# Relabelled adjacency and feature row layout, fewer and larger loads split across the sync and scalar DMA queues

A Trainium2 kernel in raw Bass, reviewed for correctness before it was run.

## The reference

~~~python
import numpy as np
import jax
import jax.numpy as jnp
def _softmax(x, axis=-1):
    return jax.nn.softmax(x, axis=axis)
def _gelu(x):
    return jax.nn.gelu(x, approximate=True)
def _silu(x):
    return jax.nn.silu(x)
def _sigmoid(x):
    return jax.nn.sigmoid(x)
def _layernorm(x, axis=-1, eps=1e-05):
    m = jnp.mean(x, axis=axis, keepdims=True)
    v = jnp.var(x, axis=axis, keepdims=True)
    return (x - m) / jnp.sqrt(v + eps)
def _scatter_add(tgt, idx, src, axis=0):
    return tgt.at[idx].add(src)
def _segment_sum(src, seg, n):
    return jax.ops.segment_sum(src, seg, n)
kernel_name = 'mk_adj_preln_d1_adj_r2_d2340b'
def setup_inputs(seed: int=0):
    np.random.seed(seed)
    _w = jnp.asarray
    def _rec_inputs():
        import jax
        import jax.numpy as jnp
        _gk = jax.random.key(seed)
        x = -0.0005207 + 1.001 * jax.random.normal(jax.random.fold_in(_gk, 1), (8192, 128), jnp.float32)
        _a = jax.random.bernoulli(jax.random.fold_in(_gk, 2), 0.000244141, (8192, 8192))
        _a = jnp.logical_or(_a, jnp.swapaxes(_a, -1, -2))
        _a = jnp.logical_or(_a, jnp.eye(8192, dtype=bool))
        _af = _a.astype(jnp.float32)
        _af = _af * jax.random.uniform(jax.random.fold_in(_gk, 3), (8192, 8192), jnp.float32, 0.05, 1)
        adj = _af
        return (x, adj)
    x, adj = _rec_inputs()
    def _L0_gnn_setup():
        import jax, jax.numpy as jnp
        import numpy as np
        N = 4096
        D_IN = 128
        D_OUT = 128
        key = jax.random.key(seed)
        k1, k2, k3 = jax.random.split(key, 3)
        x = jax.random.normal(k1, (N, D_IN), dtype=jnp.float32)
        adj = jax.random.uniform(k2, (N, N), dtype=jnp.float32)
        W = jax.random.normal(k3, (D_OUT, D_IN), dtype=jnp.float32) * (1.0 / np.sqrt(D_IN))
        return {'x': x, 'adj': adj, 'W': W}
    _L0_gnn_all = _L0_gnn_setup()
    _L0_gnn_in = {k: v for k, v in _L0_gnn_all.items() if k in ('W',)}
    del _L0_gnn_all
    return {'x': x, 'adj': adj, 'L0_gnn_W': _L0_gnn_in['W']}
def reference(x, adj, L0_gnn_W):
    import jax
    import jax.numpy as jnp
    def _L0_gnn_ref(x, adj, W):
        import jax, jax.numpy as jnp
        import numpy as np
        N = 4096
        D_IN = 128
        D_OUT = 128
        A_hat = adj + jnp.eye(adj.shape[0], dtype=adj.dtype)
        d_inv_sqrt = jnp.sum(A_hat, axis=1) ** (-0.5)
        A_norm = d_inv_sqrt[:, None] * A_hat * d_inv_sqrt[None, :]
        support = x @ W.T
        out = A_norm @ support
        return jax.nn.relu(out)
    h = jnp.maximum(_layernorm(x, axis=-1), 0.0)
    x = x + _L0_gnn_ref(h, adj, L0_gnn_W)
    return x
_drawn_inputs = setup_inputs
def setup_inputs(seed=0):
    import zlib
    import numpy as np
    out = dict(_drawn_inputs(seed))
    spreads = {}
    factors = {}
    for name, (base, spread) in spreads.items():
        noise = np.random.default_rng([zlib.crc32(name.encode()), seed]).standard_normal(out[name].shape)
        drawn = base * np.exp(spread * noise) if base else spread * noise
        out[name] = jnp.asarray(drawn.astype(out[name].dtype))
    for name, factor in factors.items():
        out[name] = (out[name] * factor).astype(out[name].dtype)
    return out
~~~

## The kernel before

This version passed the check below.

~~~python
import concourse.bass as bass
from concourse import mybir
from contextlib import ExitStack
F32 = mybir.dt.float32
F32R = mybir.dt.float32r
ALU = mybir.AluOpType
ACT = mybir.ActivationFunctionType
AX = mybir.AxisListType
def gnn_kernel(nc: bass.Bass, x: bass.AP, adj: bass.AP, w: bass.AP, out: bass.AP):
    P = 128
    N, D = x.shape
    B = 4
    Q = P // B
    G = 512
    NB = N // G
    NT = N // P
    R = G // P
    C = G // Q
    CELL = N // B // NB
    BAND = 2
    MOST = 4
    SLOTS = 2
    TURNS = 2
    BANKS = 5
    DVE_C = 5
    FIRST = 4
    JUNKS = 4
    XC = 4
    TX = NT // XC
    EPS = 1e-5
    CHAIN_X = 6
    adj_v = adj.rearrange("(bb u cc q) (b j) -> u b q bb cc j", bb=B, u=NB, cc=R, q=Q, b=B)
    x_v = x.rearrange("(b t r) f -> b r t f", b=B, t=NT, r=Q)
    out_v = out.rearrange("(b t r) f -> b r t f", b=B, t=NT, r=Q)
    def split(first, end):
        n = end - first
        k = -(-n // MOST)
        return [(first + n * i // k, n * (i + 1) // k - n * i // k) for i in range(k)] if n > 0 else []
    landing = []
    far, left, again = {}, {}, {}
    for u in range(NB):
        cells = NB - 1 - u - BAND
        far[u] = []
        per = 0 if cells <= 0 else min(R, MOST * C * CELL // (B * CELL * cells))
        for c0 in range(0, R if per else 0, per or 1):
            far[u].append(len(landing))
            landing.append(("far", u, c0, min(per, R - c0), cells))
        left[u] = []
        for v, n in split(0, u):
            left[u].append(len(landing))
            landing.append(("left", u, v, n, 0))
    for u in range(NB):
        again[u] = []
        for v, n in split(u + BAND + 1, NB):
            again[u].append(len(landing))
            landing.append(("again", u, v, n, 0))
    def transfers(m):
        kind, u, a, n, cells = landing[m]
        return n * B if kind == "far" else B * B
    landed = [16 * sum(transfers(k) for k in range(m % SLOTS, m + 1, SLOTS)) for m in range(len(landing))]
    by_act = [sum(landing[k][0] != "again" for k in range(m + 1)) for m in range(len(landing))]
    by_dve = [sum(landing[k][0] == "left" for k in range(m + 1)) for m in range(len(landing))]
    order, began, column_at, stripe_at = [], {}, {}, {}
    def column(s):
        column_at[s] = len(order)
        for i in range(max(0, s - BAND), s + 1):
            order.append((i, s, None))
    for s in range(NB):
        stripe_at[s] = len(order)
        own = [(s, v, m) for m in left[s] for v in range(landing[m][2], landing[m][2] + landing[m][3])]
        before = 0 if NB - 1 - s - BAND > 4 else min(FIRST, max(0, s - 1))
        order += own[:before]
        if s > 0:
            column(s - 1)
        order += own[before:]
    stripe_at[NB] = len(order)
    rest = [(u, v, m) for u in range(NB) for m in again[u] for v in range(landing[m][2], landing[m][2] + landing[m][3])]
    order += rest[:FIRST]
    column(NB - 1)
    order += rest[FIRST:]
    place = {(u, v): n for n, (u, v, m) in enumerate(order)}
    FAR_ROWS = NB - 1 - BAND
    def group(u, v):
        return u if v <= u + BAND else NB + u
    first_of, last_of = {}, {}
    for n, (u, v, m) in enumerate(order):
        g = group(u, v)
        first_of.setdefault(g, n)
        last_of[g] = n
    finals = [u for u in range(FAR_ROWS, NB)] + list(range(FAR_ROWS))
    ctx = ExitStack()
    with ctx:
        def sb(name, shape, dt=F32):
            return ctx.enter_context(nc.sbuf_tensor(name, shape, dt))
        def pb(name, shape):
            return ctx.enter_context(nc.psum_tensor(name, shape, F32))
        def sem(name):
            return ctx.enter_context(nc.semaphore(name))
        ident = sb("ident", [P, P])
        fold = sb("fold", [P, P])
        own_mask = sb("own_mask", [P, R, B])
        w_sb = sb("w_sb", [D, D])
        wT = sb("wT", [D, D])
        support = sb("support", [P, NT, D])
        acc = sb("acc", [D, FAR_ROWS, G])
        slot = [sb(f"slot{i}", [P, MOST * C * CELL]) for i in range(SLOTS)]
        near = [sb(f"near{i}", [P, C, 2 * CELL]) for i in range(2)]
        third = [sb(f"third{i}", [P, C, CELL]) for i in range(3)]
        adjT = [sb(f"adjT{i}", [P, R, G]) for i in range(TURNS)]
        junk = [sb(f"junk{i}", [P, G], mybir.dt.bfloat16) for i in range(JUNKS)]
        PIECES = max(len(left[u]) for u in range(NB)) + 2
        part = [sb(f"part{i}", [P, PIECES, C]) for i in range(2)]
        folded = sb("folded", [P, C])
        parts_of = [sb(f"parts_of{i}", [P, R, B + 2]) for i in range(2)]
        total = sb("total", [P, R])
        power = sb("power", [P, TX])
        dinv = sb("dinv", [P, NT])
        stats = sb("stats", [P, NT, 6])
        mean = sb("mean", [P, NT])
        gap = sb("gap", [P, NT])
        var = sb("var", [P, NT])
        rstd = sb("rstd", [P, NT])
        shift = sb("shift", [P, NT])
        h = [acc[:, i, :].rearrange("p (r d) -> p r d", d=D) for i in range(2)]
        hT = [acc[:, 2 + i, :] for i in range(2)]
        last_a = near[0][:].rearrange("p c j -> p (c j)")
        fin = [last_a[:, i * G:(i + 1) * G] for i in range(2)]
        y = [last_a[:, (2 + i) * G:(3 + i) * G].rearrange("p (r d) -> p r d", d=D) for i in range(2)]
        xin = [last_a[:, (4 + i) * G:(5 + i) * G].rearrange("p (r d) -> p r d", d=D) for i in range(2)]
        o = [last_a[:, (6 + i) * G:(7 + i) * G].rearrange("p (r d) -> p r d", d=D) for i in range(2)]
        bank = [pb(f"bank{i}", [P, G]) for i in range(BANKS)]
        pre = [pb(f"pre{i}", [P, G]) for i in range(2)]
        sums_bank = pb("sums_bank", [P, C])
        hT_bank, sup_bank = (bank[0], bank[1]), (bank[2], bank[3])
        ld_w, ident_ok, wT_ps, wT_ok = sem("ld_w"), sem("ident_ok"), sem("wT_ps"), sem("wT_ok")
        ld_x = [sem(f"ld_x{i}") for i in range(XC)]
        ld_slot = [sem(f"ld_slot{i}") for i in range(SLOTS)]
        ld_near = [sem(f"ld_near{i}") for i in range(2)]
        ld_third = [sem(f"ld_third{i}") for i in range(3)]
        stats_chain, stats_ok, var_ok, rstd_ok = sem("stats_chain"), sem("stats_ok"), sem("var_ok"), sem("rstd_ok")
        h_ok, hT_ps, hT_ok, sup_ps, sup_ok = sem("h_ok"), sem("hT_ps"), sem("hT_ok"), sem("sup_ps"), sem("sup_ok")
        act_freed, dve_freed = sem("act_freed"), sem("dve_freed")
        act_sums, dve_sums, junk_done = sem("act_sums"), sem("dve_sums"), sem("junk_done")
        folded_ok, sums_ps, masked_ok, total_ok, root_ok = (
            sem("folded_ok"), sem("sums_ps"), sem("masked_ok"), sem("total_ok"), sem("root_ok"))
        s_ready = sem("s_ready")
        t_done, used, kept_acc = sem("t_done"), sem("used"), sem("kept_acc")
        fin_ok, back_done, y_sum, y_ok, o_ok = sem("fin_ok"), sem("back_done"), sem("y_sum"), sem("y_ok"), sem("o_ok")
        ld_xin = [sem(f"ld_xin{i}") for i in range(2)]
        st_out = [sem(f"st_out{i}") for i in range(2)]
        block = ctx.enter_context(nc.Block())
        def piece(m):
            n = landing[m][3]
            return slot[m % SLOTS][:, :C * n * CELL].rearrange("p (c j) -> p c j", c=C)
        def far_block(m):
            kind, u, c0, n, cells = landing[m]
            return slot[m % SLOTS][:, :n * B * cells * CELL].rearrange("p (c k) -> p c k", c=n)
        def kept(u, v):
            if v <= u + 1:
                return near[u % 2][:, :, (v - u) * CELL:(v - u + 1) * CELL]
            return third[u % 3][:]
        def kept_cells(u):
            return min(BAND + 1, NB - u)
        @block.sync
        def _(sp):
            def load_left(m):
                kind, u, v, n, _ = landing[m]
                to = piece(m)
                for b in (0, 2, 1, 3):
                    for bb in range(B):
                        sp.dma_start(to[b * Q:(b + 1) * Q, bb * R:(bb + 1) * R, :],
                                     adj_v[u, b, :, bb, :, v * CELL:(v + n) * CELL]).then_inc(ld_slot[m % SLOTS], 16)
            def load_far(m):
                kind, u, c0, n, cells = landing[m]
                to = far_block(m).rearrange("p c (b j) -> p c b j", b=B)
                rows = adj_v.rearrange("u b q bb cc j -> u bb cc q b j")
                for bb in (0, 2, 1, 3):
                    for c in range(n):
                        sp.dma_start(to[bb * Q:(bb + 1) * Q, c, :, :],
                                     rows[u, bb, c0 + c, :, :, (NB - cells) * CELL:]).then_inc(ld_slot[m % SLOTS], 16)
            def slot_free(m):
                if m >= SLOTS:
                    kind, u, v, n, _ = landing[m - SLOTS]
                    if kind == "again":
                        sp.wait_ge(t_done, place[u, v + n - 1] + 1)
                    else:
                        sp.wait_ge(act_freed, by_act[m - SLOTS])
                    if kind == "left":
                        sp.wait_ge(dve_freed, by_dve[m - SLOTS])
            def load_kept(u):
                n = min(2, NB - u)
                if u >= 2:
                    sp.wait_ge(t_done, place[u - 2, u - 1] + 1)
                for b in (0, 2, 1, 3):
                    for bb in range(B):
                        sp.dma_start(near[u % 2][b * Q:(b + 1) * Q, bb * R:(bb + 1) * R, :n * CELL],
                                     adj_v[u, b, :, bb, :, u * CELL:(u + n) * CELL]).then_inc(ld_near[u % 2], 16)
                if u + BAND < NB:
                    if u >= 3:
                        sp.wait_ge(t_done, place[u - 3, u - 1] + 1)
                    for b in (0, 2, 1, 3):
                        for bb in range(B):
                            sp.dma_start(third[u % 3][b * Q:(b + 1) * Q, bb * R:(bb + 1) * R, :],
                                         adj_v[u, b, :, bb, :, (u + 2) * CELL:(u + 3) * CELL]).then_inc(ld_third[u % 3], 16)
            def load_xin(n):
                u = finals[n]
                for b in range(B):
                    sp.dma_start(xin[n % 2][b * Q:(b + 1) * Q, :, :],
                                 x_v[b, :, u * R:(u + 1) * R, :]).then_inc(ld_xin[n % 2], 16)
            def store(n):
                u = finals[n]
                sp.wait_ge(o_ok, n + 1)
                for b in range(B):
                    sp.dma_start(out_v[b, :, u * R:(u + 1) * R, :],
                                 o[n % 2][b * Q:(b + 1) * Q, :, :]).then_inc(st_out[n % 2], 16)
                if n + 2 < NB:
                    load_xin(n + 2)
            sp.dma_start(w_sb[:], w).then_inc(ld_w, 16)
            for q in range(XC):
                for b in (0, 2, 1, 3):
                    sp.dma_start(support[b * Q:(b + 1) * Q, q * TX:(q + 1) * TX, :],
                                 x_v[b, :, q * TX:(q + 1) * TX, :]).then_inc(ld_x[q], 16)
            for u in range(NB):
                for m in far[u]:
                    slot_free(m)
                    load_far(m)
                for m in left[u]:
                    slot_free(m)
                    load_left(m)
                load_kept(u)
            stored = 0
            for u in range(FAR_ROWS):
                for m in again[u]:
                    slot_free(m)
                    load_left(m)
                if u == 0:
                    sp.wait_ge(t_done, column_at[NB - 1] + BAND + 1)
                    load_xin(0)
                    load_xin(1)
                elif u >= 2:
                    done = NB - FAR_ROWS + u - 1
                    while stored < done:
                        store(stored)
                        stored += 1
            while stored < NB:
                store(stored)
                stored += 1
            for c in range(2):
                sp.wait_ge(st_out[c], 16 * B * NB // 2)
        @block.gpsimd
        def _(pool):
            nc.gpsimd.memset(ident[:], 0.0).then_inc(ident_ok, 1)
            nc.gpsimd.memset(fold[:], 0.0).then_inc(ident_ok, 1)
            nc.gpsimd.memset(own_mask[:], 0.0).then_inc(ident_ok, 1)
            pool.wait_ge(ident_ok, 3)
            nc.gpsimd.affine_select(out=ident[:], in_=ident[:], compare_op=ALU.not_equal, fill=1.0, base=0,
                                    pattern=[[-1, P]], channel_multiplier=1).then_inc(ident_ok, 1)
            for k in range(-(B - 1), B):
                pool.wait_ge(ident_ok, 4 + k + B - 1)
                nc.gpsimd.affine_select(out=fold[:], in_=fold[:], compare_op=ALU.not_equal, fill=1.0, base=k * Q,
                                        pattern=[[-1, P]], channel_multiplier=1).then_inc(ident_ok, 1)
            for b in range(B):
                pool.wait_ge(ident_ok, 11 + b)
                nc.gpsimd.memset(own_mask[b * Q:(b + 1) * Q, :, b:b + 1], 1.0).then_inc(ident_ok, 1)
            pool.wait_ge(ident_ok, 15)
            for i in range(2):
                nc.gpsimd.memset(parts_of[i][:], 1.0).then_inc(ident_ok, 1)
            nc.gpsimd.memset(power[:], -0.5).then_inc(ident_ok, 1)
            pool.wait_ge(ident_ok, 18)
            for q in range(XC):
                pool.wait_ge(var_ok, q + 1)
                ts = slice(q * TX, (q + 1) * TX)
                nc.gpsimd.tensor_tensor(rstd[:, ts], var[:, ts], power[:], ALU.pow).then_inc(rstd_ok, 1)
                pool.wait_ge(rstd_ok, q + 1)
                nc.gpsimd.tensor_tensor(shift[:, ts], mean[:, ts], rstd[:, ts], ALU.mult).then_inc(stats_ok, 1)
            for u in range(NB):
                pool.wait_ge(total_ok, u + 1)
                nc.gpsimd.tensor_tensor(dinv[:, u * R:(u + 1) * R], total[:], power[:, :R], ALU.pow).then_inc(root_ok, 1)
            for n in range(NB):
                pool.wait_ge(ld_xin[n % 2], 16 * B * (n // 2 + 1))
                if n >= 2:
                    pool.wait_ge(st_out[n % 2], 16 * B * (n // 2))
                pool.wait_ge(y_ok, n + 1)
                nc.gpsimd.tensor_tensor(o[n % 2], y[n % 2], xin[n % 2], ALU.add).then_inc(o_ok, 1)
        @block.tensor
        def _(pe):
            pe.wait_ge(ident_ok, 18)
            pe.wait_ge(ld_w, 16)
            nc.tensor.transpose(pre[0][:, :D], w_sb[:], ident[:]).then_inc(wT_ps, 1)
            def h_transpose(b):
                pe.wait_ge(h_ok, R * (b + 1))
                for r in range(R):
                    ins = nc.tensor.transpose(hT_bank[b % 2][:, r * P:(r + 1) * P], h[b % 2][:, r, :], ident[:])
                ins.then_inc(hT_ps, 1)
            def h_product(b):
                pe.wait_ge(hT_ok, b + 1)
                if b >= 2:
                    pe.wait_ge(sup_ok, b - 1)
                for r in range(R):
                    ins = nc.tensor.matmul(sup_bank[b % 2][:, r * D:(r + 1) * D], hT[b % 2][:, r * P:(r + 1) * P], wT[:],
                                           start=True, stop=True)
                ins.then_inc(sup_ps, 1)
            pe.wait_ge(wT_ok, 1)
            h_transpose(0)
            for b in range(NB):
                if b + 1 < NB:
                    h_transpose(b + 1)
                h_product(b)
            def fold_sums(u):
                pe.wait_ge(folded_ok, u + 1)
                nc.tensor.matmul(sums_bank[:], fold[:], folded[:], start=True, stop=True).then_inc(sums_ps, 1)
            def rows_back(n):
                pe.wait_ge(fin_ok, n + 1)
                if n >= 2:
                    pe.wait_ge(y_sum, n - 1)
                for r in range(R):
                    ins = nc.tensor.transpose(pre[n % 2][:, r * P:(r + 1) * P], fin[n % 2][:, r * P:(r + 1) * P], ident[:])
                ins.then_inc(back_done, 1)
            def product(n):
                u, v, m = order[n]
                g = group(u, v)
                pe.wait_ge(t_done, n + 1)
                pe.wait_ge(s_ready, v + 1)
                if n == first_of[g] and g >= BANKS:
                    if g - BANKS < FAR_ROWS:
                        pe.wait_ge(kept_acc, g - BANKS + 1)
                    else:
                        pe.wait_ge(fin_ok, g - BANKS - FAR_ROWS + 1)
                for r in range(R):
                    ins = nc.tensor.matmul(bank[g % BANKS][:], support[:, v * R + r, :], adjT[n % TURNS][:, r, :],
                                           start=(n == first_of[g] and r == 0), stop=(n == last_of[g] and r == R - 1))
                ins.then_inc(used, 1)
            back = 0
            for s in range(NB + 1):
                end = stripe_at[s + 1] if s < NB else len(order)
                early = stripe_at[s] if s == 0 else min(column_at[s - 1], stripe_at[s] + 1)
                for n in range(stripe_at[s], early):
                    product(n)
                if s > 0:
                    fold_sums(s - 1)
                for n in range(early, end):
                    product(n)
                    if back < NB and n >= 4 + last_of[finals[back] if back < NB - FAR_ROWS else NB + finals[back]]:
                        rows_back(back)
                        back += 1
            while back < NB:
                rows_back(back)
                back += 1
        @block.scalar
        def _(act):
            def layernorm(b):
                act.wait_ge(stats_ok, b // (TX // R) + 1)
                if b >= 2:
                    act.wait_ge(hT_ps, b - 1)
                for r in range(R):
                    t = b * R + r
                    nc.scalar.activation(h[b % 2][:, r, :], support[:, t, :], ACT.Relu, bias=shift[:, t:t + 1],
                                         scale=rstd[:, t:t + 1]).then_inc(h_ok, 1)
            def far_sums(m):
                kind, u, c0, n, cells = landing[m]
                act.wait_ge(ld_slot[m % SLOTS], landed[m])
                for c in range(n):
                    ins = nc.scalar.activation(far_block(m)[:, c, :], far_block(m)[:, c, :], ACT.Copy,
                                               accum_out=parts_of[u % 2][:, c0 + c, B + 1:B + 2])
                ins.then_inc(act_freed, 1)
            def late_sums(cells, u, k, before):
                n = cells.shape[2]
                for c in range(DVE_C, C):
                    at = before * (C - DVE_C) + c - DVE_C
                    if at >= JUNKS:
                        act.wait_ge(junk_done, at - JUNKS + 1)
                    nc.scalar.activation(junk[at % JUNKS][:, :n], cells[:, c, :], ACT.Copy,
                                         accum_out=part[u % 2][:, k, c:c + 1]).then_inc(junk_done, 1)
            def left_sums(m, k, before):
                act.wait_ge(ld_slot[m % SLOTS], landed[m])
                late_sums(piece(m), landing[m][1], k, before)
                act.wait_ge(junk_done, (before + 1) * (C - DVE_C))
                act.sem_inc(act_freed, 1)
            def keep(u):
                act.wait_ge(used, last_of[u] + 1)
                nc.scalar.activation(acc[:, u, :], bank[u % BANKS][:], ACT.Copy).then_inc(kept_acc, 1)
            def relu(n):
                act.wait_ge(y_sum, n + 1)
                for r in range(R):
                    t = finals[n] * R + r
                    ins = nc.scalar.activation(y[n % 2][:, r, :], y[n % 2][:, r, :], ACT.Relu, scale=dinv[:, t:t + 1])
                ins.then_inc(y_ok, 1)
            act.wait_ge(ident_ok, 18)
            summed = 0
            for s in range(NB):
                if s >= 2:
                    act.wait_ge(total_ok, s - 1)
                if s == 0:
                    for b in range(NB):
                        layernorm(b)
                        if b % 4 == 3:
                            far_sums(far[0][b // 4])
                else:
                    for m in far[s]:
                        far_sums(m)
                for k, m in enumerate(left[s]):
                    left_sums(m, k, summed)
                    summed += 1
                act.wait_ge(ld_near[s % 2], 16 * B * B * (s // 2 + 1))
                late_sums(near[s % 2][:, :, :min(2, NB - s) * CELL], s, len(left[s]), summed)
                summed += 1
                act.wait_ge(junk_done, summed * (C - DVE_C))
                act.sem_inc(act_sums, 1)
                if s >= BAND + 1:
                    keep(s - BAND - 1)
            for n in range(NB):
                relu(n)
        @block.vector
        def _(dve):
            def row_statistics(q):
                dve.wait_ge(ld_x[q], 16 * B)
                for t in range(q * TX, (q + 1) * TX):
                    ins = nc.vector.bn_stats(stats[:, t, :], support[:, t, :])
                ins.then_inc(stats_chain, 1)
            def statistics(q):
                ts = slice(q * TX, (q + 1) * TX)
                done = q * CHAIN_X
                dve.wait_ge(stats_chain, done + 1)
                even, odd = stats[:, ts, 0:3], stats[:, ts, 3:6]
                nc.vector.tensor_tensor(mean[:, ts], even[:, :, 1], odd[:, :, 1], ALU.add).then_inc(stats_chain, 1)
                nc.vector.tensor_tensor(gap[:, ts], even[:, :, 1], odd[:, :, 1], ALU.subtract).then_inc(stats_chain, 1)
                nc.vector.tensor_tensor(var[:, ts], even[:, :, 2], odd[:, :, 2], ALU.add).then_inc(stats_chain, 1)
                dve.wait_ge(stats_chain, done + 3)
                nc.vector.tensor_scalar(mean[:, ts], mean[:, ts], -0.5, None, ALU.mult)
                nc.vector.scalar_tensor_tensor(out=gap[:, ts], in0=gap[:, ts], scalar=D / 4, in1=gap[:, ts],
                                               op0=ALU.mult, op1=ALU.mult).then_inc(stats_chain, 1)
                dve.wait_ge(stats_chain, done + 5)
                nc.vector.tensor_tensor(var[:, ts], var[:, ts], gap[:, ts], ALU.add).then_inc(stats_chain, 1)
                dve.wait_ge(stats_chain, done + CHAIN_X)
                nc.vector.tensor_scalar(var[:, ts], var[:, ts], 1 / D, EPS, ALU.mult, ALU.add).then_inc(var_ok, 1)
            def hT_out(b):
                dve.wait_ge(hT_ps, b + 1)
                if b >= 2:
                    dve.wait_ge(sup_ps, b - 1)
                nc.vector.tensor_copy(hT[b % 2], hT_bank[b % 2][:]).then_inc(hT_ok, 1)
            def support_out(b):
                dve.wait_ge(sup_ps, b + 1)
                nc.vector.tensor_copy(support[:, b * R:(b + 1) * R, :].rearrange("p a f -> p (a f)"),
                                      sup_bank[b % 2][:]).then_inc(sup_ok, 1)
            def early_sums(cells, u, k, most):
                return nc.vector.tensor_reduce(part[u % 2][:, k, :most], cells[:, :most, :], AX.X, ALU.add)
            def transposes(n):
                u, v, m = order[n]
                if n >= TURNS:
                    dve.wait_ge(used, n - TURNS + 1)
                if m is None:
                    cells = kept(u, v)
                else:
                    dve.wait_ge(ld_slot[m % SLOTS], landed[m])
                    off = (v - landing[m][2]) * CELL
                    cells = piece(m)[:, :, off:off + CELL]
                nc.vector.transpose(adjT[n % TURNS][:].rearrange("p t (c i) -> p t c i", i=Q),
                                    cells.rearrange("p c (t r) -> p t c r", r=Q)).then_inc(t_done, 1)
                if m is not None and v == landing[m][2] + landing[m][3] - 1:
                    if landing[m][0] == "left":
                        early_sums(piece(m), u, left[u].index(m), DVE_C).then_inc(dve_freed, 1)
            def kept_sums(u):
                n = min(2, NB - u)
                dve.wait_ge(ld_near[u % 2], 16 * B * B * (u // 2 + 1))
                ins = early_sums(near[u % 2][:, :, :n * CELL], u, len(left[u]), DVE_C)
                if u + BAND < NB:
                    dve.wait_ge(ld_third[u % 3], 16 * B * B * (u // 3 + 1))
                    ins = early_sums(third[u % 3], u, len(left[u]) + 1, C)
                ins.then_inc(dve_sums, 1)
            def fold_parts(u):
                count = len(left[u]) + (2 if u + BAND < NB else 1)
                dve.wait_ge(act_sums, u + 1)
                dve.wait_ge(dve_sums, u + 1)
                nc.vector.tensor_reduce(folded[:], part[u % 2][:, :count, :].rearrange("p k c -> p c k"),
                                        AX.X, ALU.add).then_inc(folded_ok, 1)
            def totals(u):
                dve.wait_ge(sums_ps, u + 1)
                nc.vector.tensor_tensor(parts_of[u % 2][:, :, :B], sums_bank[:].rearrange("p (b c) -> p c b", b=B),
                                        own_mask[:], ALU.mult).then_inc(masked_ok, 1)
                dve.wait_ge(masked_ok, u + 1)
                nc.vector.tensor_reduce(total[:], parts_of[u % 2][:, :, :B + (2 if far[u] else 1)],
                                        AX.X, ALU.add).then_inc(total_ok, 1)
            def scale_support(u):
                dve.wait_ge(root_ok, u + 1)
                for r in range(R):
                    t = u * R + r
                    ins = nc.vector.tensor_scalar(support[:, t, :], support[:, t, :], dinv[:, t:t + 1], None, ALU.mult)
                ins.then_inc(s_ready, 1)
            def by_quarter(block):
                return block.rearrange("p (b c q) -> p b c q", b=B, c=R)
            def finish(n):
                u = finals[n]
                to = fin[n % 2].rearrange("p (c b q) -> p b c q", b=B, c=R)
                if n == 0:
                    dve.wait_ge(t_done, column_at[NB - 1] + BAND + 1)
                if n >= 2:
                    dve.wait_ge(back_done, n - 1)
                if n < NB - FAR_ROWS:
                    dve.wait_ge(used, last_of[u] + 1)
                    nc.vector.tensor_copy(to, by_quarter(bank[u % BANKS][:])).then_inc(fin_ok, 1)
                else:
                    dve.wait_ge(used, last_of[NB + u] + 1)
                    dve.wait_ge(kept_acc, u + 1)
                    nc.vector.tensor_tensor(to, by_quarter(bank[(NB + u) % BANKS][:]), by_quarter(acc[:, u, :]),
                                            ALU.add).then_inc(fin_ok, 1)
            def combine(n):
                u = finals[n]
                dve.wait_ge(back_done, n + 1)
                if n >= 2:
                    dve.wait_ge(o_ok, n - 1)
                nc.vector.tensor_tensor(y[n % 2], pre[n % 2][:].rearrange("p (r d) -> p r d", d=D),
                                        support[:, u * R:(u + 1) * R, :], ALU.add).then_inc(y_sum, 1)
            dve.wait_ge(wT_ps, 1)
            nc.vector.tensor_copy(wT[:], pre[0][:, :D]).then_inc(wT_ok, 1)
            for q in range(XC):
                row_statistics(q)
                statistics(q)
            for b in range(NB):
                hT_out(b)
                if b > 0:
                    support_out(b - 1)
            support_out(NB - 1)
            dve.wait_ge(ident_ok, 18)
            finished = combined = 0
            for s in range(NB + 1):
                end = stripe_at[s + 1] if s < NB else len(order)
                lead = 0 if s == 0 else column_at[s - 1] - stripe_at[s]
                steps = [min(1, lead), min(2, lead), min(4, lead)]
                for n in range(stripe_at[s], end + 1):
                    at = n - stripe_at[s]
                    if s > 0:
                        if at == steps[0]:
                            fold_parts(s - 1)
                        if at == steps[1]:
                            totals(s - 1)
                        if at == steps[2]:
                            scale_support(s - 1)
                    if n < end:
                        transposes(n)
                    if s == NB and n < end:
                        if combined < finished and n >= 4 + last_of[group_of_final(finals, combined, NB, FAR_ROWS)] + 1:
                            combine(combined)
                            combined += 1
                        if finished < NB and n >= 2 + last_of[group_of_final(finals, finished, NB, FAR_ROWS)]:
                            finish(finished)
                            finished += 1
                if s < NB:
                    kept_sums(s)
            while combined < NB:
                if finished < NB:
                    finish(finished)
                    finished += 1
                combine(combined)
                combined += 1
def group_of_final(finals, n, stripes, far_rows):
    return finals[n] if n < stripes - far_rows else stripes + finals[n]
_INS = ['x', 'adj', 'L0_gnn_W']
_OUTS = [((8192, 128), 'float32')]
def kernel(**inputs):
    import numpy as _np
    import concourse.bacc as _bacc
    from concourse import mybir as _mybir
    from concourse.bass_utils import run_bass_kernel_spmd as _run
    nc = _bacc.Bacc("TRN2", target_bir_lowering=False, num_devices=1)
    arrays, args = {}, []
    for name in _INS:
        a = _np.ascontiguousarray(inputs[name])
        arrays[f"in_{name}_dram"] = a
        args.append(nc.dram_tensor(f"in_{name}_dram", a.shape, _mybir.dt.from_np(a.dtype), kind="ExternalInput").ap())
    for i, (shape, dtype) in enumerate(_OUTS):
        dt = _mybir.dt.from_np(_np.dtype(dtype))
        args.append(nc.dram_tensor(f"out_{i}_dram", shape, dt, kind="ExternalOutput").ap())
    gnn_kernel(nc, *args)
    r = _run(nc, [arrays], core_ids=[0])
    got = tuple(r.results[0][f"out_{i}_dram"] for i in range(len(_OUTS)))
    return got[0]
~~~

## The change

The change renumbers rows and columns inside each 128-row cell as (r t), so that one DMA per partition quarter can bring in a whole adjacency piece instead of four. The loads are shared between the SP and ACT queues, each taking two quarters. The transposes, row sums and final stores follow the new order, which also removes the permuting copy in `finish`. The aim is less DMA issue overhead and better use of both hardware queues.

~~~diff
--- before.py
+++ after.py
@@ -28,11 +28,12 @@
     XC = 4
     TX = NT // XC
     EPS = 1e-5
     CHAIN_X = 6
-    adj_v = adj.rearrange("(bb u cc q) (b j) -> u b q bb cc j", bb=B, u=NB, cc=R, q=Q, b=B)
-    x_v = x.rearrange("(b t r) f -> b r t f", b=B, t=NT, r=Q)
-    out_v = out.rearrange("(b t r) f -> b r t f", b=B, t=NT, r=Q)
+    adj_v = adj.rearrange("(bb u r) (b j) -> u b r bb j", bb=B, u=NB, b=B)
+    adj_far = adj.rearrange("(bb u r) (b j) -> u bb r b j", bb=B, u=NB, b=B)
+    x_v = x.rearrange("(b u r t) f -> b r u (t f)", b=B, u=NB, r=Q)
+    out_v = out.rearrange("(b u r t) f -> b u r (t f)", b=B, u=NB, r=Q)
     def split(first, end):
         n = end - first
         k = -(-n // MOST)
         return [(first + n * i // k, n * (i + 1) // k - n * i // k) for i in range(k)] if n > 0 else []
@@ -40,12 +41,12 @@
     far, left, again = {}, {}, {}
     for u in range(NB):
         cells = NB - 1 - u - BAND
         far[u] = []
-        per = 0 if cells <= 0 else min(R, MOST * C * CELL // (B * CELL * cells))
-        for c0 in range(0, R if per else 0, per or 1):
+        per = 0 if cells <= 0 else min(B, MOST * C // (R * cells))
+        for b0 in range(0, B if per else 0, per or 1):
             far[u].append(len(landing))
-            landing.append(("far", u, c0, min(per, R - c0), cells))
+            landing.append(("far", u, b0, min(per, B - b0), cells))
         left[u] = []
         for v, n in split(0, u):
             left[u].append(len(landing))
             landing.append(("left", u, v, n, 0))
@@ -53,12 +54,9 @@
         again[u] = []
         for v, n in split(u + BAND + 1, NB):
             again[u].append(len(landing))
             landing.append(("again", u, v, n, 0))
-    def transfers(m):
-        kind, u, a, n, cells = landing[m]
-        return n * B if kind == "far" else B * B
-    landed = [16 * sum(transfers(k) for k in range(m % SLOTS, m + 1, SLOTS)) for m in range(len(landing))]
+    landed = [16 * B * (m // SLOTS + 1) for m in range(len(landing))]
     by_act = [sum(landing[k][0] != "again" for k in range(m + 1)) for m in range(len(landing))]
     by_dve = [sum(landing[k][0] == "left" for k in range(m + 1)) for m in range(len(landing))]
     order, began, column_at, stripe_at = [], {}, {}, {}
     def column(s):
@@ -87,8 +85,12 @@
         g = group(u, v)
         first_of.setdefault(g, n)
         last_of[g] = n
     finals = [u for u in range(FAR_ROWS, NB)] + list(range(FAR_ROWS))
+    def last_final(n):
+        return last_of[finals[n] if n < NB - FAR_ROWS else NB + finals[n]]
+    def combined_at(n):
+        return last_final(n) + 5
     ctx = ExitStack()
     with ctx:
         def sb(name, shape, dt=F32):
             return ctx.enter_context(nc.sbuf_tensor(name, shape, dt))
@@ -110,9 +112,9 @@
         junk = [sb(f"junk{i}", [P, G], mybir.dt.bfloat16) for i in range(JUNKS)]
         PIECES = max(len(left[u]) for u in range(NB)) + 2
         part = [sb(f"part{i}", [P, PIECES, C]) for i in range(2)]
         folded = sb("folded", [P, C])
-        parts_of = [sb(f"parts_of{i}", [P, R, B + 2]) for i in range(2)]
+        parts_of = [sb(f"parts_of{i}", [P, R, 2 * B + 1]) for i in range(2)]
         total = sb("total", [P, R])
         power = sb("power", [P, TX])
         dinv = sb("dinv", [P, NT])
         stats = sb("stats", [P, NT, 6])
@@ -152,88 +154,82 @@
         def piece(m):
             n = landing[m][3]
             return slot[m % SLOTS][:, :C * n * CELL].rearrange("p (c j) -> p c j", c=C)
         def far_block(m):
-            kind, u, c0, n, cells = landing[m]
-            return slot[m % SLOTS][:, :n * B * cells * CELL].rearrange("p (c k) -> p c k", c=n)
+            kind, u, b0, n, cells = landing[m]
+            return slot[m % SLOTS][:, :R * n * cells * CELL].rearrange("p (c k) -> p c k", c=R)
         def kept(u, v):
             if v <= u + 1:
                 return near[u % 2][:, :, (v - u) * CELL:(v - u + 1) * CELL]
             return third[u % 3][:]
         def kept_cells(u):
             return min(BAND + 1, NB - u)
+        def load_cells(queue, quarters, m):
+            kind, u, v, n, _ = landing[m]
+            for b in quarters:
+                queue.dma_start(piece(m)[b * Q:(b + 1) * Q, :, :],
+                                adj_v[u, b, :, :, v * CELL:(v + n) * CELL]).then_inc(ld_slot[m % SLOTS], 16)
+        def load_far(queue, quarters, m):
+            kind, u, b0, n, cells = landing[m]
+            to = far_block(m).rearrange("p c (b j) -> p (c b) j", b=n)
+            for bb in quarters:
+                queue.dma_start(to[bb * Q:(bb + 1) * Q, :, :],
+                                adj_far[u, bb, :, b0:b0 + n, (NB - cells) * CELL:]).then_inc(ld_slot[m % SLOTS], 16)
+        def load_piece(queue, quarters, m):
+            if m >= SLOTS:
+                kind, u, v, n, _ = landing[m - SLOTS]
+                if kind == "again":
+                    queue.wait_ge(t_done, place[u, v + n - 1] + 1)
+                else:
+                    queue.wait_ge(act_freed, by_act[m - SLOTS])
+                if kind == "left":
+                    queue.wait_ge(dve_freed, by_dve[m - SLOTS])
+            if landing[m][0] == "far":
+                load_far(queue, quarters, m)
+            else:
+                load_cells(queue, quarters, m)
+        def load_kept(queue, quarters, u):
+            n = min(2, NB - u)
+            if u >= 2:
+                queue.wait_ge(t_done, place[u - 2, u - 1] + 1)
+            for b in quarters:
+                queue.dma_start(near[u % 2][b * Q:(b + 1) * Q, :, :n * CELL],
+                                adj_v[u, b, :, :, u * CELL:(u + n) * CELL]).then_inc(ld_near[u % 2], 16)
+            if u + BAND < NB:
+                if u >= 3:
+                    queue.wait_ge(t_done, place[u - 3, u - 1] + 1)
+                for b in quarters:
+                    queue.dma_start(third[u % 3][b * Q:(b + 1) * Q, :, :],
+                                    adj_v[u, b, :, :, (u + 2) * CELL:(u + 3) * CELL]).then_inc(ld_third[u % 3], 16)
+        last_piece = {(far[u] + left[u])[-1]: u for u in range(NB)}
         @block.sync
         def _(sp):
-            def load_left(m):
-                kind, u, v, n, _ = landing[m]
-                to = piece(m)
-                for b in (0, 2, 1, 3):
-                    for bb in range(B):
-                        sp.dma_start(to[b * Q:(b + 1) * Q, bb * R:(bb + 1) * R, :],
-                                     adj_v[u, b, :, bb, :, v * CELL:(v + n) * CELL]).then_inc(ld_slot[m % SLOTS], 16)
-            def load_far(m):
-                kind, u, c0, n, cells = landing[m]
-                to = far_block(m).rearrange("p c (b j) -> p c b j", b=B)
-                rows = adj_v.rearrange("u b q bb cc j -> u bb cc q b j")
-                for bb in (0, 2, 1, 3):
-                    for c in range(n):
-                        sp.dma_start(to[bb * Q:(bb + 1) * Q, c, :, :],
-                                     rows[u, bb, c0 + c, :, :, (NB - cells) * CELL:]).then_inc(ld_slot[m % SLOTS], 16)
-            def slot_free(m):
-                if m >= SLOTS:
-                    kind, u, v, n, _ = landing[m - SLOTS]
-                    if kind == "again":
-                        sp.wait_ge(t_done, place[u, v + n - 1] + 1)
-                    else:
-                        sp.wait_ge(act_freed, by_act[m - SLOTS])
-                    if kind == "left":
-                        sp.wait_ge(dve_freed, by_dve[m - SLOTS])
-            def load_kept(u):
-                n = min(2, NB - u)
-                if u >= 2:
-                    sp.wait_ge(t_done, place[u - 2, u - 1] + 1)
-                for b in (0, 2, 1, 3):
-                    for bb in range(B):
-                        sp.dma_start(near[u % 2][b * Q:(b + 1) * Q, bb * R:(bb + 1) * R, :n * CELL],
-                                     adj_v[u, b, :, bb, :, u * CELL:(u + n) * CELL]).then_inc(ld_near[u % 2], 16)
-                if u + BAND < NB:
-                    if u >= 3:
-                        sp.wait_ge(t_done, place[u - 3, u - 1] + 1)
-                    for b in (0, 2, 1, 3):
-                        for bb in range(B):
-                            sp.dma_start(third[u % 3][b * Q:(b + 1) * Q, bb * R:(bb + 1) * R, :],
-                                         adj_v[u, b, :, bb, :, (u + 2) * CELL:(u + 3) * CELL]).then_inc(ld_third[u % 3], 16)
             def load_xin(n):
                 u = finals[n]
                 for b in range(B):
                     sp.dma_start(xin[n % 2][b * Q:(b + 1) * Q, :, :],
-                                 x_v[b, :, u * R:(u + 1) * R, :]).then_inc(ld_xin[n % 2], 16)
+                                 x_v[b, :, u, :]).then_inc(ld_xin[n % 2], 16)
             def store(n):
                 u = finals[n]
                 sp.wait_ge(o_ok, n + 1)
                 for b in range(B):
-                    sp.dma_start(out_v[b, :, u * R:(u + 1) * R, :],
+                    sp.dma_start(out_v[b, u, :, :],
                                  o[n % 2][b * Q:(b + 1) * Q, :, :]).then_inc(st_out[n % 2], 16)
                 if n + 2 < NB:
                     load_xin(n + 2)
             sp.dma_start(w_sb[:], w).then_inc(ld_w, 16)
             for q in range(XC):
-                for b in (0, 2, 1, 3):
+                for b in (0, 1):
                     sp.dma_start(support[b * Q:(b + 1) * Q, q * TX:(q + 1) * TX, :],
-                                 x_v[b, :, q * TX:(q + 1) * TX, :]).then_inc(ld_x[q], 16)
-            for u in range(NB):
-                for m in far[u]:
-                    slot_free(m)
-                    load_far(m)
-                for m in left[u]:
-                    slot_free(m)
-                    load_left(m)
-                load_kept(u)
+                                 x_v[b, :, q * TX // R:(q + 1) * TX // R, :]).then_inc(ld_x[q], 16)
+            for m in range(again[0][0]):
+                load_piece(sp, (0, 1), m)
+                if m in last_piece:
+                    load_kept(sp, (0, 1), last_piece[m])
             stored = 0
             for u in range(FAR_ROWS):
                 for m in again[u]:
-                    slot_free(m)
-                    load_left(m)
+                    load_piece(sp, (0, 1), m)
                 if u == 0:
                     sp.wait_ge(t_done, column_at[NB - 1] + BAND + 1)
                     load_xin(0)
                     load_xin(1)
@@ -339,9 +335,9 @@
                 if s > 0:
                     fold_sums(s - 1)
                 for n in range(early, end):
                     product(n)
-                    if back < NB and n >= 4 + last_of[finals[back] if back < NB - FAR_ROWS else NB + finals[back]]:
+                    if back < NB and n >= 4 + last_final(back):
                         rows_back(back)
                         back += 1
             while back < NB:
                 rows_back(back)
@@ -355,15 +351,20 @@
                 for r in range(R):
                     t = b * R + r
                     nc.scalar.activation(h[b % 2][:, r, :], support[:, t, :], ACT.Relu, bias=shift[:, t:t + 1],
                                          scale=rstd[:, t:t + 1]).then_inc(h_ok, 1)
-            def far_sums(m):
-                kind, u, c0, n, cells = landing[m]
+            def next_piece(m):
+                load_piece(act, (2, 3), m + SLOTS)
+                if m + SLOTS in last_piece:
+                    load_kept(act, (2, 3), last_piece[m + SLOTS])
+            def far_sums(m, k):
+                u = landing[m][1]
                 act.wait_ge(ld_slot[m % SLOTS], landed[m])
-                for c in range(n):
+                for c in range(R):
                     ins = nc.scalar.activation(far_block(m)[:, c, :], far_block(m)[:, c, :], ACT.Copy,
-                                               accum_out=parts_of[u % 2][:, c0 + c, B + 1:B + 2])
+                                               accum_out=parts_of[u % 2][:, c, B + 1 + k:B + 2 + k])
                 ins.then_inc(act_freed, 1)
+                next_piece(m)
             def late_sums(cells, u, k, before):
                 n = cells.shape[2]
                 for c in range(DVE_C, C):
                     at = before * (C - DVE_C) + c - DVE_C
@@ -375,8 +376,9 @@
                 act.wait_ge(ld_slot[m % SLOTS], landed[m])
                 late_sums(piece(m), landing[m][1], k, before)
                 act.wait_ge(junk_done, (before + 1) * (C - DVE_C))
                 act.sem_inc(act_freed, 1)
+                next_piece(m)
             def keep(u):
                 act.wait_ge(used, last_of[u] + 1)
                 nc.scalar.activation(acc[:, u, :], bank[u % BANKS][:], ACT.Copy).then_inc(kept_acc, 1)
             def relu(n):
@@ -384,8 +386,14 @@
                 for r in range(R):
                     t = finals[n] * R + r
                     ins = nc.scalar.activation(y[n % 2][:, r, :], y[n % 2][:, r, :], ACT.Relu, scale=dinv[:, t:t + 1])
                 ins.then_inc(y_ok, 1)
+            for q in range(XC):
+                for b in (2, 3):
+                    act.dma_start(support[b * Q:(b + 1) * Q, q * TX:(q + 1) * TX, :],
+                                  x_v[b, :, q * TX // R:(q + 1) * TX // R, :]).then_inc(ld_x[q], 16)
+            for m in range(SLOTS):
+                load_piece(act, (2, 3), m)
             act.wait_ge(ident_ok, 18)
             summed = 0
             for s in range(NB):
                 if s >= 2:
@@ -393,12 +401,12 @@
                 if s == 0:
                     for b in range(NB):
                         layernorm(b)
                         if b % 4 == 3:
-                            far_sums(far[0][b // 4])
+                            far_sums(far[0][b // 4], b // 4)
                 else:
-                    for m in far[s]:
-                        far_sums(m)
+                    for k, m in enumerate(far[s]):
+                        far_sums(m, k)
                 for k, m in enumerate(left[s]):
                     left_sums(m, k, summed)
                     summed += 1
                 act.wait_ge(ld_near[s % 2], 16 * B * B * (s // 2 + 1))
@@ -407,10 +415,18 @@
                 act.wait_ge(junk_done, summed * (C - DVE_C))
                 act.sem_inc(act_sums, 1)
                 if s >= BAND + 1:
                     keep(s - BAND - 1)
-            for n in range(NB):
-                relu(n)
+            rectified = 0
+            for m in range(again[0][0] + SLOTS, len(landing)):
+                kind, u, v, n, _ = landing[m - SLOTS]
+                while rectified < NB and combined_at(rectified) < place[u, v + n - 1]:
+                    relu(rectified)
+                    rectified += 1
+                load_piece(act, (2, 3), m)
+            while rectified < NB:
+                relu(rectified)
+                rectified += 1
         @block.vector
         def _(dve):
             def row_statistics(q):
                 dve.wait_ge(ld_x[q], 16 * B)
@@ -454,9 +470,9 @@
                     dve.wait_ge(ld_slot[m % SLOTS], landed[m])
                     off = (v - landing[m][2]) * CELL
                     cells = piece(m)[:, :, off:off + CELL]
                 nc.vector.transpose(adjT[n % TURNS][:].rearrange("p t (c i) -> p t c i", i=Q),
-                                    cells.rearrange("p c (t r) -> p t c r", r=Q)).then_inc(t_done, 1)
+                                    cells.rearrange("p c (r t) -> p t c r", t=R)).then_inc(t_done, 1)
                 if m is not None and v == landing[m][2] + landing[m][3] - 1:
                     if landing[m][0] == "left":
                         early_sums(piece(m), u, left[u].index(m), DVE_C).then_inc(dve_freed, 1)
             def kept_sums(u):
@@ -474,35 +490,32 @@
                 nc.vector.tensor_reduce(folded[:], part[u % 2][:, :count, :].rearrange("p k c -> p c k"),
                                         AX.X, ALU.add).then_inc(folded_ok, 1)
             def totals(u):
                 dve.wait_ge(sums_ps, u + 1)
-                nc.vector.tensor_tensor(parts_of[u % 2][:, :, :B], sums_bank[:].rearrange("p (b c) -> p c b", b=B),
+                nc.vector.tensor_tensor(parts_of[u % 2][:, :, :B], sums_bank[:].rearrange("p (c b) -> p c b", b=B),
                                         own_mask[:], ALU.mult).then_inc(masked_ok, 1)
                 dve.wait_ge(masked_ok, u + 1)
-                nc.vector.tensor_reduce(total[:], parts_of[u % 2][:, :, :B + (2 if far[u] else 1)],
+                nc.vector.tensor_reduce(total[:], parts_of[u % 2][:, :, :B + 1 + len(far[u])],
                                         AX.X, ALU.add).then_inc(total_ok, 1)
             def scale_support(u):
                 dve.wait_ge(root_ok, u + 1)
                 for r in range(R):
                     t = u * R + r
                     ins = nc.vector.tensor_scalar(support[:, t, :], support[:, t, :], dinv[:, t:t + 1], None, ALU.mult)
                 ins.then_inc(s_ready, 1)
-            def by_quarter(block):
-                return block.rearrange("p (b c q) -> p b c q", b=B, c=R)
             def finish(n):
                 u = finals[n]
-                to = fin[n % 2].rearrange("p (c b q) -> p b c q", b=B, c=R)
                 if n == 0:
                     dve.wait_ge(t_done, column_at[NB - 1] + BAND + 1)
                 if n >= 2:
                     dve.wait_ge(back_done, n - 1)
                 if n < NB - FAR_ROWS:
                     dve.wait_ge(used, last_of[u] + 1)
-                    nc.vector.tensor_copy(to, by_quarter(bank[u % BANKS][:])).then_inc(fin_ok, 1)
+                    nc.vector.tensor_copy(fin[n % 2], bank[u % BANKS][:]).then_inc(fin_ok, 1)
                 else:
                     dve.wait_ge(used, last_of[NB + u] + 1)
                     dve.wait_ge(kept_acc, u + 1)
-                    nc.vector.tensor_tensor(to, by_quarter(bank[(NB + u) % BANKS][:]), by_quarter(acc[:, u, :]),
+                    nc.vector.tensor_tensor(fin[n % 2], bank[(NB + u) % BANKS][:], acc[:, u, :],
                                             ALU.add).then_inc(fin_ok, 1)
             def combine(n):
                 u = finals[n]
                 dve.wait_ge(back_done, n + 1)
@@ -537,12 +550,12 @@
                             scale_support(s - 1)
                     if n < end:
                         transposes(n)
                     if s == NB and n < end:
-                        if combined < finished and n >= 4 + last_of[group_of_final(finals, combined, NB, FAR_ROWS)] + 1:
+                        if combined < finished and n >= combined_at(combined):
                             combine(combined)
                             combined += 1
-                        if finished < NB and n >= 2 + last_of[group_of_final(finals, finished, NB, FAR_ROWS)]:
+                        if finished < NB and n >= 2 + last_final(finished):
                             finish(finished)
                             finished += 1
                 if s < NB:
                     kept_sums(s)
@@ -551,10 +564,8 @@
                     finish(finished)
                     finished += 1
                 combine(combined)
                 combined += 1
-def group_of_final(finals, n, stripes, far_rows):
-    return finals[n] if n < stripes - far_rows else stripes + finals[n]
 _INS = ['x', 'adj', 'L0_gnn_W']
 _OUTS = [((8192, 128), 'float32')]
 def kernel(**inputs):
     import numpy as _np
~~~

## The check

The check is the build for the chip, then a run in the instruction-level simulator with its race detector on. The run must end, and the outputs must be finite and agree with the reference within bounds. The ways it can end:

A. it passes
B. a data race: two accesses to the same memory (SBUF, PSUM or DRAM) that nothing orders, a PSUM bank conflict among them
C. a semaphore race: a wait that different increments can meet, or an increment or clear that is not ordered with a wait and can change what the wait sees
D. deadlock or hang: instructions wait on each other for ever, whether the build finds the cycle, the simulator stops, or the run times out
E. NaN or inf turns up in an output or on the way
F. wrong values: finite, but they differ from the reference by more than the check allows
G. a read of memory that was never written or still holds another tile's data, or an access out of bounds
H. the build refuses the kernel: no space, an operand or instruction that the hardware rules do not allow, or a check of the builder such as low-precision accumulation
I. the chip stops the program with an error

## The review, before the run

The constants are N=8192, B=4, Q=32, R=4, C=16, CELL=128, NB=16, BAND=2, SLOTS=2.

**Load semaphores against waits (highest risk).**
- For slots, `load_piece` issues two DMAs on SP and two on ACT, which is 64 per piece. `landed = 16 * B * (m // SLOTS + 1)` asks for 64 per use of the slot, so the two agree.
- For `ld_x[q]`, four DMAs give 64 against `wait_ge(ld_x[q], 16 * B)`, which agrees.
- For `ld_xin` and `st_out`, four DMAs per step match `16 * B`.
- For `ld_near` and `ld_third`, `load_kept` is now `for b in quarters:` with one DMA each. Two quarters on each queue make 64 per stripe.
- The readers of these two were not rescaled. ACT still has `act.wait_ge(ld_near[s % 2], 16 * B * B * (s // 2 + 1))`. `kept_sums` on DVE still has `16 * B * B * (u // 2 + 1)` for near and `16 * B * B * (u // 3 + 1)` for third. They ask for 256 per use.

**Can a later load make up the difference?** `ld_near[0]` holds 64 after stripe 0. The next increments come from `load_kept` for u=2, behind `queue.wait_ge(t_done, place[u - 2, u - 1] + 1)`, that is, after the transpose of cell (0,1).
- Stripe 0 has no entries in `order`, so DVE goes straight to `kept_sums(0)` and stops there with `t_done` at 0.
- ACT finishes the layernorms and the four far pieces of stripe 0, then stops at the same value.
- SP stops before piece 6, which needs `act_freed` at 5 while ACT has given 4.
- PE waits in `fold_sums(0)` on `folded_ok`, and Pool waits on `total_ok`.

No engine can move. Over the whole run `ld_near[0]` would reach only 8 × 64 = 512, while its last wait asks for 2048.

**Slot reuse.** ACT refills a slot only after waiting on `act_freed` and, for left pieces, `dve_freed`, or, for again pieces, on `t_done`. SP waits on the same values, so neither queue overwrites a slot in use. A far piece is at most 4·1·13·128 = 6656 of 8192 elements, so it fits.

**ACT as issuer.** Pieces 0 and 1 are issued before any wait. `next_piece(1)` reaches piece 3, which is in `last_piece`, so ACT does issue its half of `load_kept(0)`. Each stripe has at least four pieces, so ACT reaches `load_kept(u)` inside stripe u, where column u-1 can proceed. ACT's new waits do not themselves make a cycle.

**Layout.**
- The source `[128, 4, n*128]` flattens as (q t) bb j. The destination `[32, 16, n*128]` has c = t·4 + bb, so the element order agrees.
- `cells.rearrange("p c (r t) -> p t c r", t=R)` puts column r·4+t on partition b·32+r, which is where `support` tile v·R+t holds that row.
- Output columns are t·128 + bb·32 + q, so `finish` needs no permutation.
- `sums_bank` as "(c b)" fits `own_mask`.

**Row sums.** `parts_of` has 9 columns, set to 1.0 first. Far pieces fill columns 5 to 8 and the reduce covers `B + 1 + len(far[u])`, so no column is stale and the identity's 1 is counted once.

**DMA operand shapes.** Source and destination now differ in shape with equal element counts, such as `xin` `[32,4,128]` against `x_v[b, :, u, :]` `[32,512]`. Each side has at most three dimensions. The earlier version used matching shapes, so a builder refusal remains possible. No code shown settles it.

**PSUM.** Banks, start flags and the `kept_acc` and `fin_ok` guards are unchanged. Nothing new races there.

**Numerics.** Sums are regrouped in fp32 only, which is safe.

The least trusted place is the pair of `16 * B * B` waits on `ld_near`, set against the four DMAs that `load_kept` now issues.

A 2%, B 2%, C 2%, D 82%, E 1%, F 2%, G 1%, H 7%, I 1%

Forecast: D

## The result

The version deadlocked.

~~~text
DeadlockException: Deadlock detected!
simulate(): machine quiescent with 36 timeline(s) still parked — deadlock:
  core 0 I-2787: parked on DeviceAcquire { device: Engine { engine: Activation, component: WAIT_STAGE }, role: OTHER, parts: DeviceParts { mask: 65535, mode: 0 } }
  core 0 I-2787: parked on SemWait { wait: SyncWait { sync_type: semaphore, id: 110, ant_name: Some("ld_near0"), wait_mode: sem_ge_imm, wait_value: Some(256), wait_reg: None }, receive_overhead_ns: 8 }
  core 0 I-2788: parked on DeviceAcquire { device: Engine { engine: Activation, component: WAIT_STAGE }, role: OTHER, parts: DeviceParts { mask: 65535, mode: 0 } }
  core 0 I-2789: parked on DeviceAcquire { device: Engine { engine: Activation, component: WAIT_STAGE }, role: OTHER, parts: DeviceParts { mask: 65535, mode: 0 } }
  core 0 I-2790: parked on DeviceAcquire { device: Engine { engine: Activation, component: WAIT_STAGE }, role: OTHER, parts: DeviceParts { mask: 65535, mode: 0 } }
  core 0 I-2792: parked on DeviceAcquire { device: Engine { engine: Activation, component: WAIT_STAGE }, role: OTHER, parts: DeviceParts { mask: 65535, mode: 0 } }
  core 0 I-2794: parked on DeviceAcquire { device: Engine { engine: Activation, component: WAIT_STAGE }, role: OTHER, parts: DeviceParts { mask: 65535, mode: 0 } }
  core 0 I-2796: parked on DeviceAcquire { device: Engine { engine: Activation, component: ISSUE_QUEUE }, role: OTHER, parts: DeviceParts { mask: 65535, mode: 0 } }
  core 0 I-2796: parked on DeviceAcquire { device: Engine { engine: Activation, component: SEQ }, role: OTHER, parts: DeviceParts { mask: 65535, mode: 0 } }
  core 0 I-4925: parked on SemWait { wait: SyncWait { sync_type: semaphore, id: 110, ant_name: Some("ld_near0"), wait_mode: sem_ge_imm, wait_value: Some(256), wait_reg: None }, receive_overhead_ns: 7 }
  core 0 I-4927: parked on DeviceAcquire { device: Engine { engine: DVE, component: WAIT_STAGE }, role: OTHER, parts: DeviceParts { mask: 65535, mode: 0 } }
  core 0 I-4929: parked on DeviceAcquire { device: Engine { engine: DVE, component: WAIT_STAGE }, role: OTHER, parts: DeviceParts { mask: 65535, mode: 0 } }
  core 0 I-682: parked on SemWait { wait: SyncWait { sync_type: semaphore, id: 132, ant_name: Some("total_ok"), wait_mode: sem_ge_imm, wait_value: Some(1), wait_reg: None }, receive_overhead_ns: 35 }
  core 0 I-684: parked on DeviceAcquire { device: Engine { engine: Pool, component: WAIT_STAGE }, role: OTHER, parts: DeviceParts { mask: 65535, mode: 0 } }
[cut]
~~~

## The repair

A later version passed the same check. Against the failing version:

~~~diff
--- before.py
+++ after.py
@@ -409,7 +409,7 @@
                 for k, m in enumerate(left[s]):
                     left_sums(m, k, summed)
                     summed += 1
-                act.wait_ge(ld_near[s % 2], 16 * B * B * (s // 2 + 1))
+                act.wait_ge(ld_near[s % 2], 16 * B * (s // 2 + 1))
                 late_sums(near[s % 2][:, :, :min(2, NB - s) * CELL], s, len(left[s]), summed)
                 summed += 1
                 act.wait_ge(junk_done, summed * (C - DVE_C))
@@ -477,10 +477,10 @@
                         early_sums(piece(m), u, left[u].index(m), DVE_C).then_inc(dve_freed, 1)
             def kept_sums(u):
                 n = min(2, NB - u)
-                dve.wait_ge(ld_near[u % 2], 16 * B * B * (u // 2 + 1))
+                dve.wait_ge(ld_near[u % 2], 16 * B * (u // 2 + 1))
                 ins = early_sums(near[u % 2][:, :, :n * CELL], u, len(left[u]), DVE_C)
                 if u + BAND < NB:
-                    dve.wait_ge(ld_third[u % 3], 16 * B * B * (u // 3 + 1))
+                    dve.wait_ge(ld_third[u % 3], 16 * B * (u // 3 + 1))
                     ins = early_sums(third[u % 3], u, len(left[u]) + 1, C)
                 ins.then_inc(dve_sums, 1)
             def fold_parts(u):
~~~

## Which parts matter

Each of these was run through the same check:

- only the part of the repair at lines 412 to 412 (from `act.wait_ge(ld_near[s % 2], 16 * B * B * (s // 2 + 1))`) of the failing version: deadlocked, as before
- only the part of the repair at lines 480 to 483 (from `dve.wait_ge(ld_near[u % 2], 16 * B * B * (u // 2 + 1))`) of the failing version: deadlocked, as before

## Why

**The fault.** The change cut the number of DMAs that fill `near` and `third`, but left three waits counting the old number.

- Before, `load_kept` issued 16 DMAs for each buffer: `for b in (0, 2, 1, 3)` and inside it `for bb in range(B)`. At 16 per DMA that is 256 per use, which is `16 * B * B`.
- After, `load_kept` has only `for b in quarters:`, called with `(0, 1)` on SP and `(2, 3)` on ACT. That is four DMAs, or 64 per use.
- The reading side kept `16 * B * B` on `ld_near` in the ACT stripe loop, and on both `ld_near` and `ld_third` in `kept_sums`.

Each DMA carries `.then_inc(..., 16)` however many bytes it moves, so fewer, larger DMAs raise the semaphore less.

**How it stops.** `ld_near[0]` reaches 64 after the loads for stripe 0.

On DVE, stripe 0 has no entry in `order`, so `kept_sums(0)` runs before any transpose and waits for 256. On ACT, the same 256 is awaited after the layernorms and the four far pieces, ahead of `act.sem_inc(act_sums, 1)`.

The next loads that raise `ld_near[0]` belong to u=2. They stand behind `queue.wait_ge(t_done, place[u - 2, u - 1] + 1)`, so they need the transpose of cell (0, 1). On DVE that transpose comes after `kept_sums(0)`. It also comes after `fold_parts(0)`, which needs ACT's `act_sums`. The missing 192 can therefore never arrive.

The message agrees. I-2787, among parked Activation entries, and I-4925, followed by parked DVE entries, both wait for `ld_near0` at 256. I-682, followed by a Pool entry, waits for `total_ok` at 1, which DVE would give later. The list is cut, so the places of SP and PE come from the code alone.

**The repair.** All three changed lines turn `16 * B * B` into `16 * B`, which is 64 per use and equals what four DMAs give. This is a cure. Each wait still asks for the full count of its load, and the next use of the same buffer cannot add to the count early because of its `t_done` gate. The whole repair passed.

The runs of parts show that both places are needed.

- **ACT line alone:** DVE stays at `kept_sums(0)`. By the code, ACT then stops no later than `next_piece` after the left piece of stripe 1, whose refill needs `dve_freed`.
- **DVE lines alone:** DVE passes `kept_sums(0)`, but at n = 0 of s = 1 it meets `fold_parts(0)` before the first transpose. That waits for `act_sums`, which ACT has not given.

Those two stopping places are read from the code. The runs report only that each part deadlocked.

**Not settled by a run.** The `ld_near` and `ld_third` lines of `kept_sums` were not run apart. By arithmetic the `ld_third` line is needed too: it would ask 256 of a semaphore holding 64, and the next increment, for u=3, waits on a later transpose (not run).

The new row order, the `"p c (r t) -> p t c r"` transposes, the split over two queues and the plain copy in `finish` have no part in the fault. They are unchanged in the version that passed.

## On a chip

It would hang on a chip as well, because the wait values are in the program and the increments cannot reach them. The Trainium skill, in "Debugging Trainium Hangs", lists an unsatisfiable semaphore wait as a usual cause of a hang, reported when the execution timeout expires. No chip run is shown.

## The review in hindsight

The review was right. The step that decided it was counting increments per use for each semaphore whose DMAs the change rewrote, rather than only for those whose waits the change had edited. That set 64 against 256 for `ld_near` and `ld_third`. It then asked whether a later load could make up the difference, and closed that with the `t_done` gate before u=2. The predicted value, 256 on `ld_near[0]` for both ACT and DVE, and Pool waiting on `total_ok`, match the message.

One statement is wrong, though harmless. The review says "A far piece is at most 4·1·13·128 = 6656 of 8192 elements". That is the size for stripe 0 only. At u=5, `cells` is 8 and `per` is 2, which gives 4·2·8·128 = 8192, the whole slot. It still fits, because `per` is bounded by `MOST * C // (R * cells)`. The limit should have been read from that expression rather than from the first trip.

## What to carry to other kernels

When a change merges or splits DMAs, list every semaphore they raise, recount the increments per use, and compare with every wait on every engine, including waits in lines the change does not touch. A DMA raises its semaphore by a fixed amount and not by its bytes, so merging loads lowers the count. When a wait asks too much, check whether the next increment lies behind that same wait; if it does, the engines stop for good. A wait value repeated on two engines must be corrected on both: here each place repaired alone still deadlocked.
